# Earlier transposition of the second batch's input in the opening of the Q/K projection, with a new PSUM bank map for the transposes

A Trainium2 kernel in raw Bass, reviewed for correctness before it was run.

## The reference

~~~python
import numpy as np
import jax
import jax.numpy as jnp
def _softmax(x, axis=-1):
    return jax.nn.softmax(x, axis=axis)
def _gelu(x):
    return jax.nn.gelu(x, approximate=True)
def _silu(x):
    return jax.nn.silu(x)
def _sigmoid(x):
    return jax.nn.sigmoid(x)
def _layernorm(x, axis=-1, eps=1e-05):
    m = jnp.mean(x, axis=axis, keepdims=True)
    v = jnp.var(x, axis=axis, keepdims=True)
    return (x - m) / jnp.sqrt(v + eps)
def _scatter_add(tgt, idx, src, axis=0):
    return tgt.at[idx].add(src)
def _segment_sum(src, seg, n):
    return jax.ops.segment_sum(src, seg, n)
kernel_name = 'mk_sandwich_d1_jaxref_r8_c21502'
def setup_inputs(seed: int=0):
    np.random.seed(seed)
    _w = jnp.asarray
    def _L0_attn_setup():
        import jax, jax.numpy as jnp
        import numpy as np
        Q_DIM = 512
        N_HEADS = 32
        HEAD_DIM = 128
        INNER = N_HEADS * HEAD_DIM
        EPS = 1e-06
        def rms_norm(x, w):
            xf = x.astype(jnp.float32)
            var = jnp.mean(xf * xf, axis=-1, keepdims=True)
            return (w.astype(jnp.float32) * xf * jax.lax.rsqrt(var + EPS)).astype(x.dtype)
        key = jax.random.key(seed)
        ks = jax.random.split(key, 12)
        s = 1.0 / np.sqrt(Q_DIM)
        return {'hidden_states': jax.random.normal(ks[0], (2, 256, Q_DIM), dtype=jnp.float32), 'Wq': jax.random.normal(ks[1], (Q_DIM, INNER), dtype=jnp.float32) * s, 'bq': jnp.zeros((INNER,), dtype=jnp.float32), 'Wk': jax.random.normal(ks[2], (Q_DIM, INNER), dtype=jnp.float32) * s, 'bk': jnp.zeros((INNER,), dtype=jnp.float32), 'Wv': jax.random.normal(ks[3], (Q_DIM, INNER), dtype=jnp.float32) * s, 'bv': jnp.zeros((INNER,), dtype=jnp.float32), 'Wo': jax.random.normal(ks[4], (INNER, Q_DIM), dtype=jnp.float32) * s, 'bo': jnp.zeros((Q_DIM,), dtype=jnp.float32), 'gq': jnp.ones((INNER,), dtype=jnp.float32), 'gk': jnp.ones((INNER,), dtype=jnp.float32)}
    _L0_attn_in = _L0_attn_setup()
    def _L0_ffn_setup():
        import jax, jax.numpy as jnp
        import numpy as np
        MAX_THRESHOLD = 1.0 / 8.0
        SCALING = 32.0 / 16.0
        key = jax.random.key(seed)
        ks = jax.random.split(key, 8)
        B_, S, D, O, E, R = (4, 256, 512, 512, 8, 16)
        sd = 1.0 / np.sqrt(D)
        return {'x': jax.random.normal(ks[0], (B_, S, D), jnp.float32), 'W_base': jax.random.normal(ks[1], (O, D), jnp.float32) * sd, 'b_base': jax.random.normal(ks[2], (O,), jnp.float32) * 0.01, 'W_gate': jax.random.normal(ks[3], (E, D), jnp.float32) * sd, 'W_thr': jax.random.normal(ks[4], (1, D), jnp.float32) * sd, 'b_thr': jax.random.normal(ks[5], (1,), jnp.float32) * 0.01, 'A': jax.random.normal(ks[6], (E, R, D), jnp.float32) * sd, 'B': jax.random.normal(ks[7], (O,), jnp.float32)[None, :, None] * jnp.zeros((E, O, R), jnp.float32) + jax.random.normal(jax.random.fold_in(key, 7), (E, O, R), jnp.float32) * (1.0 / np.sqrt(R))}
    _L0_ffn_in = _L0_ffn_setup()
    _d = {'L0_attn_hidden_states': _L0_attn_in['hidden_states'], 'L0_attn_Wq': _L0_attn_in['Wq'], 'L0_attn_bq': _L0_attn_in['bq'], 'L0_attn_Wk': _L0_attn_in['Wk'], 'L0_attn_bk': _L0_attn_in['bk'], 'L0_attn_Wv': _L0_attn_in['Wv'], 'L0_attn_bv': _L0_attn_in['bv'], 'L0_attn_Wo': _L0_attn_in['Wo'], 'L0_attn_bo': _L0_attn_in['bo'], 'L0_attn_gq': _L0_attn_in['gq'], 'L0_attn_gk': _L0_attn_in['gk'], 'L0_ffn_W_base': _L0_ffn_in['W_base'], 'L0_ffn_b_base': _L0_ffn_in['b_base'], 'L0_ffn_W_gate': _L0_ffn_in['W_gate'], 'L0_ffn_W_thr': _L0_ffn_in['W_thr'], 'L0_ffn_b_thr': _L0_ffn_in['b_thr'], 'L0_ffn_A': _L0_ffn_in['A'], 'L0_ffn_B': _L0_ffn_in['B']}
    _x0 = _d['L0_attn_hidden_states']
    _d['L0_attn_hidden_states'] = jax.random.normal(jax.random.fold_in(jax.random.key(seed), 1), (2, 512, 512), dtype=_x0.dtype)
    del _x0
    return _d
def reference(L0_attn_hidden_states, L0_attn_Wq, L0_attn_bq, L0_attn_Wk, L0_attn_bk, L0_attn_Wv, L0_attn_bv, L0_attn_Wo, L0_attn_bo, L0_attn_gq, L0_attn_gk, L0_ffn_W_base, L0_ffn_b_base, L0_ffn_W_gate, L0_ffn_W_thr, L0_ffn_b_thr, L0_ffn_A, L0_ffn_B):
    def _L0_attn_ref(hidden_states, Wq, bq, Wk, bk, Wv, bv, Wo, bo, gq, gk):
        import jax, jax.numpy as jnp
        import numpy as np
        Q_DIM = 512
        N_HEADS = 32
        HEAD_DIM = 128
        INNER = N_HEADS * HEAD_DIM
        EPS = 1e-06
        def rms_norm(x, w):
            xf = x.astype(jnp.float32)
            var = jnp.mean(xf * xf, axis=-1, keepdims=True)
            return (w.astype(jnp.float32) * xf * jax.lax.rsqrt(var + EPS)).astype(x.dtype)
        B, S, _ = hidden_states.shape
        q = hidden_states @ Wq + bq
        k = hidden_states @ Wk + bk
        v = hidden_states @ Wv + bv
        q = rms_norm(q, gq)
        k = rms_norm(k, gk)
        q = q.reshape(B, S, N_HEADS, HEAD_DIM).transpose(0, 2, 1, 3)
        k = k.reshape(B, S, N_HEADS, HEAD_DIM).transpose(0, 2, 1, 3)
        v = v.reshape(B, S, N_HEADS, HEAD_DIM).transpose(0, 2, 1, 3)
        scale = 1.0 / np.sqrt(HEAD_DIM)
        attn = jnp.einsum('bhqd,bhkd->bhqk', q.astype(jnp.float32), k.astype(jnp.float32)) * scale
        attn = jax.nn.softmax(attn, axis=-1)
        out = jnp.einsum('bhqk,bhkd->bhqd', attn, v.astype(jnp.float32))
        out = out.transpose(0, 2, 1, 3).reshape(B, S, INNER).astype(hidden_states.dtype)
        return out @ Wo + bo
    def _L0_ffn_ref(x, W_base, b_base, W_gate, W_thr, b_thr, A, B):
        import jax, jax.numpy as jnp
        import numpy as np
        MAX_THRESHOLD = 1.0 / 8.0
        SCALING = 32.0 / 16.0
        base = jnp.einsum('bsd,od->bso', x, W_base) + b_base
        D = x.shape[-1]
        xf = x.reshape(-1, D)
        gate_logits = jax.nn.softmax(xf @ W_gate.T, axis=-1)
        thresholds = jax.nn.sigmoid(xf @ W_thr.T + b_thr) * MAX_THRESHOLD
        adapted = gate_logits - thresholds
        selected = (adapted >= 0).astype(x.dtype)
        weights = adapted * selected
        wsum = jnp.sum(weights, axis=-1, keepdims=True)
        wsum = jnp.where(wsum == 0, jnp.ones_like(wsum), wsum)
        weights = weights / wsum
        h = jnp.einsum('nd,erd->ner', xf, A)
        moe = jnp.einsum('ner,ne,eor->no', h, weights, B) * SCALING
        out = base + moe.reshape(base.shape)
        return out
    x = L0_attn_hidden_states
    x = x + _layernorm(_L0_attn_ref(_layernorm(x, axis=-1), L0_attn_Wq, L0_attn_bq, L0_attn_Wk, L0_attn_bk, L0_attn_Wv, L0_attn_bv, L0_attn_Wo, L0_attn_bo, L0_attn_gq, L0_attn_gk), axis=-1)
    x = x + _layernorm(_L0_ffn_ref(_layernorm(x, axis=-1), L0_ffn_W_base, L0_ffn_b_base, L0_ffn_W_gate, L0_ffn_W_thr, L0_ffn_b_thr, L0_ffn_A, L0_ffn_B), axis=-1)
    return x
_drawn_inputs = setup_inputs
def setup_inputs(seed=0):
    import zlib
    import numpy as np
    out = dict(_drawn_inputs(seed))
    spreads = {'L0_attn_bq': (0.0, 0.1),
     'L0_attn_bk': (0.0, 0.8),
     'L0_attn_bv': (0.0, 0.1),
     'L0_attn_bo': (0.0, 0.1),
     'L0_attn_gq': (1.0, 0.2),
     'L0_attn_gk': (1.0, 0.2)}
    factors = {'L0_ffn_b_base': 8.0}
    for name, (base, spread) in spreads.items():
        noise = np.random.default_rng([zlib.crc32(name.encode()), seed]).standard_normal(out[name].shape)
        drawn = base * np.exp(spread * noise) if base else spread * noise
        out[name] = jnp.asarray(drawn.astype(out[name].dtype))
    for name, factor in factors.items():
        out[name] = (out[name] * factor).astype(out[name].dtype)
    return out
~~~

## The kernel before

This version passed the check below.

Parts that the change does not touch are left out, as marked.

~~~python
from contextlib import ExitStack
import concourse.bass as bass
from concourse import mybir
F32 = mybir.dt.float32
F32R = mybir.dt.float32r
ALU = mybir.AluOpType
ACT = mybir.ActivationFunctionType
AX = mybir.AxisListType
P = 128
def build(nc, x, w_qk, w_v, w_o, tables, bo, w_base, w_in, b_t, b_base, b_thr, out):
    NT = x.shape[0]
    D = x.shape[2]
    C = D // P
    HEADS = w_qk.shape[0]
    INNER = HEADS * P
    PAIRS = HEADS // 2
    TB = NT // 2
    S = TB * P
    TOK = NT * P
    E = 8
    R = P // E
    IN = P + E + 1
    WIDE = 2 * P
    LN_EPS, RMS_EPS = 1e-5, 1e-6
    SCORE_SCALE = float(P) ** -0.5
    assert C == TB == 4 and S == 512
    BY_BATCH = [(par, g) for b in range(2) for par in range(2) for g in (2 * b, 2 * b + 1)]
    q_k_scratch = nc.dram_tensor("q_k_scratch", [HEADS, P, 2, TOK], F32, kind="Internal").ap()
    with ExitStack() as ctx:
        def sb(name, shape, dt=F32, stack=ctx):
            return stack.enter_context(nc.sbuf_tensor(name, shape, dt))
        def sem(name):
            return ctx.enter_context(nc.semaphore(name))
        ps = ctx.enter_context(nc.psum_tensor("ps", [P, 8, 512], F32))
        SCORE, TRANS, WORK = 0, 4, 6
        LAST_TRANS = (4, 5, 0, 1)
        Z = ((4, 5, 6, 7), (7, 2, 3, 6))
        HIDDEN = (2, 0)
        BASE = ((0, 1, 4, 5), (4, 5, 6, 7))
        HW = (6, 2)
        y = sb("y", [P, NT, D])
        xh = sb("xh", [P, C, TOK], F32R)
        xl = sb("xl", [P, C, TOK], F32R)
        ident = sb("ident", [P, P])
        ones = sb("ones", [P, P])
        tab = sb("tab", [P, 5, HEADS])
        wv_stage = sb("wv_stage", [P, C, 2 * P])
        wv_hi = sb("wv_hi", [P, 2, C, 2 * P], F32R)
        wv_lo = sb("wv_lo", [P, 2, C, 2 * P], F32R)
        wo_stage = sb("wo_stage", [P, 2, D])
        wb_stage = sb("wb_stage", [P, C, D])
        in_stage = sb("in_stage", [P, w_in.shape[1]])
        in_hi = sb("in_hi", [P, w_in.shape[1]], F32R)
        in_lo = sb("in_lo", [P, w_in.shape[1]], F32R)
        bt_stage = sb("bt_stage", [P, D])
        thr_bias = sb("thr_bias", [P, 1])
        stats = sb("stats", [P, 4, NT, 6])
        mv = sb("mv", [P, 4, NT, 2])
        var_eps = sb("var_eps", [P, 4, NT])
        rstd = sb("rstd", [P, 4, NT])
        nmr = sb("nmr", [P, 4, NT])
        sq_eps = sb("sq_eps", [P, 2 * NT])
        q_k_bias = sb("q_k_bias", [P, 2, 2])
        v_bias = sb("v_bias", [P, 2, 1])
        minus_half = sb("minus_half", [P, 2 * NT])
        rms = sb("rms", [P, 2 * NT])
        neg_max = sb("neg_max", [P, 2, TB])
        row_sum = sb("row_sum", [P, 2, TB])
        row_inv = sb("row_inv", [P, 2, TB])
        with ExitStack() as a_only:
            wa_stage = sb("wa_stage", [P, 2, 2, C, P], F32, a_only)
            wa_hi = sb("wa_hi", [P, 2, 2, C, P], F32R, a_only)
            wa_lo = sb("wa_lo", [P, 2, 2, C, P], F32R, a_only)
            qk_out = sb("qk_out", [P, 2, 2, TOK], F32, a_only)
            squares = sb("squares", [P, 2, 2, TOK], F32, a_only)
            acc = sb("acc", [P, 2, TOK], F32, a_only)
        vh = sb("vh", [P, NT, 2 * P], F32R)
        vl = sb("vl", [P, NT, 2 * P], F32R)
        oth = sb("oth", [P, 2, TOK], F32R)
        otl = sb("otl", [P, 2, TOK], F32R)
        pth = sb("pth", [P, TB, S], F32R)
        ptl = sb("ptl", [P, TB, S], F32R)
        wo_hi = sb("wo_hi", [P, 2, 2, D], F32R)
        wo_lo = sb("wo_lo", [P, 2, 2, D], F32R)
        qk_in = sb("qk_in", [P, 4, 2, S])
        qk_hi = sb("qk_hi", [P, 2, 2, S], F32R)
        qk_lo = sb("qk_lo", [P, 2, 2, S], F32R)
        rms_row = sb("rms_row", [P, 2, TOK])
        prob = sb("prob", [P, TB, S])
        def factors(b, w):
            return rms_row[:, w, b * S:(b + 1) * S]
        wb_hi = wv_hi[:, :, :, :].rearrange("p a c n -> p (a c n)").rearrange("p (c n) -> p c n", c=C)
# ... lines 93 to 113 left out
        x_turned = sem("x_turned")
        xh_ready = sem("xh_ready")
        xl_ready = sem("xl_ready")
        wa_loaded = [sem("wa_loaded0"), sem("wa_loaded1")]
# ... lines 118 to 121 left out
        sq_ready = sem("sq_ready")
        qk_out_ready = sem("qk_out_ready")
        acc_ready = sem("acc_ready")
        stored = [sem("stored0"), sem("stored1")]
# ... lines 126 to 184 left out
        def _(sp):
# ... lines 186 to 200 left out
            def phase_a(i, by_batch=False, last=False):
                for par in range(2):
                    if not last:
                        sp.wait_ge(wa_lo_ready, 2 * i + par + 1)
                        load_wa(2 * i + 2 + par, par)
                    sp.wait_ge(qk_out_ready, 8 * i + (6 + 2 * par if by_batch else 4 * par + 4))
                    sp.dma_start(q_k_scratch[bass.ds(2 * i + par, 1)].rearrange("a p w n -> p (a w) n"),
                                 qk_out[:, par]).then_inc(stored[par], 16)
# ... lines 209 to 254 left out
        def _(pool):
            pool.memset(ident[:, :], 0.0).then_inc(const_ready, 1)
            pool.memset(ones[:, :], 1.0).then_inc(const_ready, 1)
            pool.memset(minus_half[:, :], -0.5).then_inc(const_ready, 1)
            pool.wait_ge(const_ready, 3)
            pool.affine_select(out=ident[:, :], in_=ident[:, :], compare_op=ALU.not_equal, fill=1.0,
                               base=0, pattern=[[-1, P]], channel_multiplier=1).then_inc(const_ready, 1)
            roots = [0]
# ... lines 263 to 294 left out
            def add_squares(pos):
                par, g = BY_BATCH[pos]
                w, cols = g % 2, slice(g // 2 * S, (g // 2 + 1) * S)
                pool.wait_ge(acc_ready, 2 * HEADS if pos < 2 else 2 * HEADS + pos - 1)
                pool.wait_ge(sq_ready, 8 * (PAIRS - 1) + pos + 1)
                pool.tensor_tensor(acc[:, w, cols], acc[:, w, cols], squares[:, par, w, cols],
                                   ALU.add).then_inc(acc_ready, 1)
            def rms_roots(b):
                cols = slice(NT * b, NT * b + NT)
                inverse_root(rms[:, cols], sq_eps[:, cols], rms_ready)
            def scale_qk(p, s):
                b = s // 2
# ... lines 307 to 328 left out
            prepare_qk(0, 2, 2)
            split_wo(0, 0, 0)
            split_wo(0, 0, 1)
            prepare_qk(0, 3, 3)
            split_wv(1, 1, 0)
            split_wv(1, 1, 2)
            def pair_steps(p, par, last=False):
                for s in range(4):
                    prepare_qk(p + 1, s, 4 * p + 4 + s)
                    if s < 2:
                        split_wo(p + 1, 1 - par, s)
                    elif not last:
                        split_wv(p + 2, par, 2 * (s - 2))
            with pool.Fori(0, (PAIRS - 2) // 2) as i:
                pair_steps(2 * i, 0)
                pair_steps(2 * i + 1, 1)
            pair_steps(PAIRS - 2, 0, last=True)
            pool.wait_ge(ffn_hi_ready, 3)
            pool.tensor_tensor(wb_lo, wb_stage[:, :, :], f32(wb_hi), ALU.subtract).then_inc(ffn_lo_ready, 1)
            pool.tensor_tensor(in_lo[:, :], in_stage[:, :], f32(in_hi[:, :]), ALU.subtract).then_inc(ffn_lo_ready, 1)
            pool.tensor_tensor(bt_lo, bt_stage[:, :], f32(bt_hi), ALU.subtract).then_inc(ffn_lo_ready, 1)
            def add_x(b):
                for t in range(TB * b + 1, TB * b + TB, 2):
                    pool.wait_ge(y_normed, t - b)
                    pool.tensor_tensor(y[:, t, :], y[:, t, :], x_again[:, t, :], ALU.add).then_inc(x_added, 1)
            def add_ffn(t):
                pool.wait_ge(ffn_normed, t + 1)
                pool.tensor_tensor(y[:, t, :], y[:, t, :], x_again[:, t, :], ALU.add).then_inc(out_ready[0], 1)
            ln_roots(1, 0, TB)
            pool.wait_ge(x_reloaded, 16 * NT)
            add_x(0)
            ln_roots(2, 0, TB)
            ln_roots(1, TB, TB)
            add_x(1)
            ln_roots(2, TB, TB)
            ln_roots(3, 0, TB)
            add_ffn(0)
            add_ffn(2)
            for t in range(TB, NT):
                ln_roots(3, t, 1)
                if t == TB + 1:
                    add_ffn(TB)
        @block.scalar
        def _(act):
            def split_wa(par, count):
                act.wait_ge(wa_loaded[par], count)
                act.activation(wa_hi[:, par], wa_stage[:, par], ACT.Copy).then_inc(wa_hi_ready, 1)
            def norm_x(b):
                act.wait_ge(nmr_ready, b + 1)
                for t in range(TB * b, TB * b + TB, 2):
                    act.activation(y[:, t, :], y[:, t, :], ACT.Identity, bias=nmr[:, 0, t:t + 1],
                                   scale=rstd[:, 0, t:t + 1]).then_inc(x_normed[0], 1)
            def high_x(b):
                for t in range(TB * b, TB * b + TB):
                    act.wait_ge(x_turned, t + 1)
                    act.activation(xh[:, :, t * P:(t + 1) * P],
                                   ps[:, t, :].rearrange("p (c n) -> p c n", c=C), ACT.Copy).then_inc(xh_ready, 1)
            norm_x(0)
            split_wa(0, 16)
            high_x(0)
            split_wa(1, 16)
            act.wait_ge(tab_loaded, 16)
            norm_x(1)
            def bias_columns(h, par):
                act.activation(q_k_bias[:, par, :], tab[:, 0:2, bass.ds(h, 1)].rearrange(
                    "p w a -> p (w a)"), ACT.Copy).then_inc(bias_ready, 1)
            def square(par, g, count):
                w, b = g % 2, g // 2
                act.wait_ge(qk_product, count)
                act.activation(squares[:, par, w, b * S:(b + 1) * S], ps[:, 4 * par + g, :],
                               ACT.Square, bias=q_k_bias[:, par, w:w + 1]).then_inc(sq_ready, 1)
            bias_columns(0, 0)
            bias_columns(1, 1)
            act.wait_ge(bias_ready, 2)
            for pos, (par, g) in enumerate(BY_BATCH):
                square(par, g, pos + 1)
                if pos == 3:
                    high_x(1)
                if pos == 5:
                    split_wa(0, 32)
            def phase_a(i):
                for par in range(2):
                    split_wa(1 - par, 16 * (i + 1 + par))
                    bias_columns(2 * i + par, par)
                    act.wait_ge(bias_ready, 2 * i + par + 1)
                    act.wait_ge(acc_ready, 4 * i + 2 * par + 2)
                    for g in range(4):
                        square(par, g, 8 * i + 4 * par + g + 1)
            def split_wv(pair, slot, c):
                act.activation(wv_hi[:, slot, c:c + 2, :], wv_stage[:, c:c + 2, :],
                               ACT.Copy).then_inc(wv_hi_ready, 1)
            def split_wo(pair, slot, h):
                act.activation(wo_hi[:, slot, h, :], wo_stage[:, h, :], ACT.Copy).then_inc(wo_hi_ready, 1)
            with act.Fori(1, PAIRS - 1) as i:
                phase_a(i)
            act.wait_ge(wv_loaded, 16)
            split_wv(0, 0, 0)
            split_wv(0, 0, 2)
            split_wa(1, 16 * PAIRS)
            for pos, (par, g) in enumerate(BY_BATCH[0:7]):
                if pos == 0 or pos == 2:
                    act.wait_ge(acc_ready, 2 * HEADS - 2 + pos)
                    bias_columns(HEADS - 2 + par, par)
                    act.wait_ge(bias_ready, HEADS - 1 + par)
                square(par, g, 8 * (PAIRS - 1) + pos + 1)
            def evacuate_v(item, tile, bank):
                act.wait_ge(v_product, item)
                act.activation(vh[:, tile:tile + 2, :], ps[:, bank, :].rearrange("p (t n) -> p t n", t=2),
                               ACT.Copy).then_inc(vh_ready, 1)
            def prepare_qk(s, m):
                act.wait_ge(qk_scaled, m + 1)
                act.activation(qk_hi[:, s % 2], qk_in[:, s], ACT.Copy).then_inc(qk_hi_ready, 1)
            def spread(b, banks):
                for w in range(2):
                    act.wait_ge(rms_spread, 2 * b + w + 1)
                    act.activation(factors(b, w), ps[:, banks[w], :],
                                   ACT.Copy).then_inc(rms_row_ready, 1)
            spread(0, (4, 5))
            square(*BY_BATCH[7], 8 * PAIRS)
            prepare_qk(0, 0)
            evacuate_v(1, 0, 1)
            evacuate_v(2, 2, WORK + 1)
            prepare_qk(1, 1)
            act.wait_ge(stored[0], 16 * PAIRS)
            act.wait_ge(stored[1], 16 * PAIRS)
            def evacuate_o(s, n, bank=WORK + 1):
                act.wait_ge(o_product, n + 1)
                sl, b = s % 2, s // 2
                act.activation(oth[:, sl, b * S:(b + 1) * S], ps[:, bank, :], ACT.Identity,
                               bias=v_bias[:, sl, :]).then_inc(oth_ready, 1)
            def exponentials(n, sl, i):
                act.wait_ge(max_ready, 4 * n + i + 1)
                act.activation(prob[:, i, :], ps[:, SCORE + i, :], ACT.Exp, bias=neg_max[:, sl, i:i + 1],
                               accum_out=row_sum[:, sl, i:i + 1]).then_inc(exp_ready, 1)
            def high_pt(n, i, bank=None):
                act.wait_ge(pt_product, 4 * n + i + 1)
                act.activation(pth[:, :, i * P:(i + 1) * P],
                               ps[:, TRANS + i % 2 if bank is None else bank, :].rearrange("p (k q) -> p k q", k=TB),
                               ACT.Copy).then_inc(pth_ready, 1)
            def v_bias_column(h, sl, n):
                act.activation(v_bias[:, sl, :], tab[:, 4, bass.ds(h, 1)], ACT.Copy).then_inc(bias_ready, 1)
                act.wait_ge(bias_ready, HEADS + n + 1)
            def step(p, s, weights, first=False):
# ... lines 472 to 521 left out
            def ffn_weights():
                act.wait_ge(ffn_loaded, 16 * 4)
                act.activation(wb_hi, wb_stage[:, :, :], ACT.Copy).then_inc(ffn_hi_ready, 1)
                act.activation(in_hi[:, :], in_stage[:, :], ACT.Copy).then_inc(ffn_hi_ready, 1)
                act.activation(bt_hi, bt_stage[:, :], ACT.Copy).then_inc(ffn_hi_ready, 1)
            def norm_y(b):
                act.wait_ge(nmr_ready, 3 + 2 * b)
# ... lines 529 to 539 left out
            def high_z(b, tiles):
                for t in (TB * b + k for k in tiles):
                    act.wait_ge(z_turned, t + 1)
                    act.activation(xh[:, :, t * P:(t + 1) * P],
                                   ps[:, Z[b][t % TB], :].rearrange("p (c n) -> p c n", c=C),
                                   ACT.Copy).then_inc(zh_ready, 1)
            def gate_exps(b):
                gb = slice(TB * b, TB * b + TB)
                act.wait_ge(gate_in, 2 * b + 1)
                act.activation(g_e[:, gb, :], g_e[:, gb, :], ACT.Exp).then_inc(gate_exp, 1)
                act.wait_ge(gate_in, 2 * b + 2)
                act.activation(g_s[:, 1, gb], g_s[:, 0, gb], ACT.Exp, scale=-1.0).then_inc(gate_exp, 1)
            def high_hw(b):
                act.wait_ge(hw_turned, b + 1)
                act.activation(hw_hi[:, b, :], ps[:, HW[b], :], ACT.Copy).then_inc(hw_hi_ready, 1)
            def norm_ffn(t, count):
                act.wait_ge(nmr_ready, count)
                act.activation(x_again[:, t, :], x_again[:, t, :], ACT.Identity, bias=nmr[:, 3, t:t + 1],
                               scale=rstd[:, 3, t:t + 1]).then_inc(ffn_normed, 1)
            N = 4 * PAIRS - 2
            evacuate_o(1, N - 1)
            for i in range(TB):
                exponentials(N, 0, i)
            ffn_weights()
            v_bias_column(HEADS - 2, 0, N)
            v_bias_column(HEADS - 1, 1, N + 1)
            high_pt(N, 0)
            high_pt(N, 1)
            exponentials(N + 1, 1, 0)
            exponentials(N + 1, 1, 1)
            high_pt(N, 2)
            high_pt(N, 3)
            exponentials(N + 1, 1, 2)
            exponentials(N + 1, 1, 3)
            for i in range(TB):
                high_pt(N + 1, i, LAST_TRANS[i])
            evacuate_o(2, N)
            evacuate_o(3, N + 1, bank=WORK)
            norm_y(0)
            make_z(0)
            high_z(0, range(TB))
            norm_y(1)
            gate_exps(0)
            make_z(1)
            high_hw(0)
            high_z(1, range(TB))
            for t in range(TB):
                norm_ffn(t, 7)
            gate_exps(1)
            high_hw(1)
            for t in range(TB, NT):
                norm_ffn(t, t + 4)
        @block.tensor
        def _(pe):
            def three(outp, lhs, rhs, first, last):
                pe.matmul(outp, lhs[0], rhs[0], start=first, stop=False)
                pe.matmul(outp, lhs[0], rhs[1], start=False, stop=False)
                return pe.matmul(outp, lhs[1], rhs[0], start=False, stop=last)
            pe.wait_ge(const_ready, 4)
            def turn_x(b):
                for t in range(TB * b, TB * b + TB):
                    pe.wait_ge(x_normed[t % 2], t // 2 + 1)
                    for c in range(C):
                        ins = pe.transpose(ps[:, t, c * P:(c + 1) * P], y[:, t, c * P:(c + 1) * P], ident[:, :])
                    ins.then_inc(x_turned, 1)
            def q_or_k(par, g):
                w, b = g % 2, g // 2
                cols = slice(b * S, (b + 1) * S)
                for c in range(C):
                    ins = three(ps[:, 4 * par + g, :], (wa_hi[:, par, w, c], wa_lo[:, par, w, c]),
                                (xh[:, c, cols], xl[:, c, cols]), c == 0, c == C - 1)
                ins.then_inc(qk_product, 1)
            turn_x(0)
            pe.wait_ge(xl_ready, TB)
            for pos, (par, g) in enumerate(BY_BATCH):
                if pos == 0 or pos == 2:
                    pe.wait_ge(wa_lo_ready, par + 1)
                if pos == 4:
                    pe.wait_ge(qk_out_ready, 4)
                    turn_x(1)
                    pe.wait_ge(xl_ready, NT)
                q_or_k(par, g)
            def phase_a(i):
                for par in range(2):
                    pe.wait_ge(wa_lo_ready, 2 * i + par + 1)
                    for g in range(4):
                        q_or_k(par, g)
            with pe.Fori(1, PAIRS - 1) as i:
                phase_a(i)
            def v_item(slot, tile, bank):
                for k in range(2):
                    cols = slice((tile + k) * P, (tile + k + 1) * P)
                    for c in range(C):
                        ins = three(ps[:, bank, 2 * P * k:2 * P * (k + 1)], (xh[:, c, cols], xl[:, c, cols]),
                                    (wv_hi[:, slot, c], wv_lo[:, slot, c]), c == 0, c == C - 1)
                ins.then_inc(v_product, 1)
            def column_sums(b, bank):
                for w in range(2):
                    for t in range(TB):
                        col = NT * b + TB * w + t
                        tok = slice((TB * b + t) * P, (TB * b + t + 1) * P)
                        ins = pe.matmul(ps[:, bank, col:col + 1], acc[:, w, tok], ones[:, 0:1],
                                        start=True, stop=True)
                ins.then_inc(col_sums, 1)
            def spread(b, banks):
                for w in range(2):
                    pe.wait_ge(diag_ready, 2 * b + w + 1)
                    pe.matmul(ps[:, banks[w], :], ones[:, :], factors(b, w),
                              start=True, stop=True).then_inc(rms_spread, 1)
            done = 8 * (PAIRS - 1)
            for pos, (par, g) in enumerate(BY_BATCH):
                if pos == 0 or pos == 2:
                    pe.wait_ge(wa_lo_ready, HEADS - 1 + par)
                q_or_k(par, g)
                if pos == 4:
                    pe.wait_ge(acc_ready, 2 * HEADS + 4)
                    pe.wait_ge(qk_out_ready, done + 4)
                    column_sums(0, 0)
                if pos == 6:
                    spread(0, (4, 5))
            pe.wait_ge(wv_lo_ready, 2)
            v_item(0, 0, 1)
            pe.wait_ge(acc_ready, 2 * HEADS + 8)
            pe.wait_ge(qk_out_ready, done + 8)
            column_sums(1, 2)
            v_item(0, 2, WORK + 1)
            pe.wait_ge(var_ready, 4)
            pe.wait_ge(rms_row_ready, 2)
            pe.wait_ge(vl_ready, 1)
            def y_item(slot, tile, bank):
                cols = slice(tile * P, (tile + 1) * P)
                for h in range(2):
                    ins = three(ps[:, bank, :], (oth[:, h, cols], otl[:, h, cols]),
                                (wo_hi[:, slot, h, :], wo_lo[:, slot, h, :]), h == 0, h == 1)
                ins.then_inc(y_product, 1)
            def scores(n, sl):
                for i in range(TB):
# ... lines 677 to 679 left out
            def turn_probs(n, i, bank=None):
# ... lines 681 to 685 left out
                for k in range(TB):
                    ins = pe.transpose(ps[:, bank, k * P:(k + 1) * P],
                                       prob[:, i, k * P:(k + 1) * P], ident[:, :])
                ins.then_inc(pt_product, 1)
            def attend(n, sl, b, bank):
                d = slice(sl * P, (sl + 1) * P)
                for half in range(2):
                    pe.wait_ge(ptl_ready, 4 * n + 2 * half + 2)
                    cols = slice(half * 2 * P, (half + 1) * 2 * P)
                    for k in range(TB):
                        ins = three(ps[:, bank, cols], (vh[:, TB * b + k, d], vl[:, TB * b + k, d]),
                                    (pth[:, k, cols], ptl[:, k, cols]), k == 0, k == TB - 1)
                ins.then_inc(o_product, 1)
            def step(p, s, par, y_items=2, first=False):
                n = 4 * p + s
# ... lines 701 to 741 left out
            N = 4 * PAIRS - 2
# ... lines 743 to 766 left out
            def turn_z(b, tiles):
                for k in tiles:
                    pe.wait_ge(z_ready[k % 2], 2 * b + k // 2 + 1)
                    for c in range(C):
                        ins = pe.transpose(ps[:, Z[b][k], c * P:(c + 1) * P],
                                           z[:, k, c * P:(c + 1) * P], ident[:, :])
                    ins.then_inc(z_turned, 1)
            def hidden(b):
                for k in range(TB):
                    t = TB * b + k
                    pe.wait_ge(zl_ready, t + 1)
                    cols = slice(t * P, (t + 1) * P)
                    half = slice(WIDE * (k % 2), WIDE * (k % 2 + 1))
                    for c in range(C):
                        rhs = slice(c * IN, c * IN + WIDE)
                        ins = three(ps[:, HIDDEN[b] + k // 2, half], (xh[:, c, cols], xl[:, c, cols]),
                                    (in_hi[:, rhs], in_lo[:, rhs]), c == 0, c == C - 1)
                ins.then_inc(hidden_ready, 1)
            def base(b, k):
                cols = slice((TB * b + k) * P, (TB * b + k + 1) * P)
                for c in range(C):
                    three(ps[:, BASE[b][k], :], (xh[:, c, cols], xl[:, c, cols]),
                          (wb_hi[:, c, :], wb_lo[:, c, :]), c == 0, False)
            def turn_hw(b):
                pe.wait_ge(hw_ready, b + 1)
                for k in range(TB):
                    ins = pe.transpose(ps[:, HW[b], k * P:(k + 1) * P], hw[:, b, k * P:(k + 1) * P], ident[:, :])
                ins.then_inc(hw_turned, 1)
            def experts(b, k):
                pe.wait_ge(hw_lo_ready, b + 1)
                cols = slice(k * P, (k + 1) * P)
                three(ps[:, BASE[b][k], :], (hw_hi[:, b, cols], hw_lo[:, b, cols]), (bt_hi, bt_lo),
                      False, True).then_inc(ffn_product, 1)
            turn_z(0, range(TB))
# ... lines 801 to 813 left out
            for k in range(3):
                base(1, k)
            turn_hw(1)
            for k in range(3):
                experts(1, k)
            base(1, 3)
            experts(1, 3)
        @block.vector
        def _(dve):
            links, measured, roots = [0], [0], [0]
            def link(ins):
                links[0] += 1
                ins.then_inc(chain, 1)
                dve.wait_ge(chain, links[0])
            def tile_stats(src, stage, t):
                dve.bn_stats(stats[:, stage, t, :], src[:, t, :]).then_inc(stats_ready, 1)
            def tile_moments(stage, t):
                measured[0] += 1
                dve.wait_ge(stats_ready, measured[0])
                dve.bn_aggr(mv[:, stage, t, :], stats[:, stage, t, :]).then_inc(mv_ready, 1)
            def moments(src, stage, tiles, before=None):
                for j, t in enumerate(tiles):
                    if before:
                        before(t)
                    tile_stats(src, stage, t)
                    if j:
                        tile_moments(stage, tiles[j - 1])
                tile_moments(stage, tiles[-1])
            def variances(stage, t, k):
                tiles = slice(t, t + k)
                dve.wait_ge(mv_ready, measured[0])
                dve.tensor_scalar(var_eps[:, stage, tiles], mv[:, stage, tiles, 1], LN_EPS, None,
                                  ALU.add).then_inc(var_ready, 1)
            def wait_roots():
                roots[0] += 1
                dve.wait_ge(rstd_ready, roots[0])
            def offsets(stage, t, k):
                tiles = slice(t, t + k)
                wait_roots()
                dve.scalar_tensor_tensor(out=nmr[:, stage, tiles], in0=mv[:, stage, tiles, 0], scalar=-1.0,
                                         in1=rstd[:, stage, tiles], op0=ALU.mult,
                                         op1=ALU.mult).then_inc(nmr_ready, 1)
            def low_wa(par):
                dve.tensor_tensor(wa_lo[:, par], wa_stage[:, par], f32(wa_hi[:, par]),
                                  ALU.subtract).then_inc(wa_lo_ready, 1)
            def norm_x(b):
                moments(y, 0, range(TB * b, TB * b + TB), before=lambda t: dve.wait_ge(x_loaded[t], 16))
                variances(0, TB * b, TB)
                offsets(0, TB * b, TB)
                for t in range(TB * b + 1, TB * b + TB, 2):
                    dve.tensor_scalar(y[:, t, :], y[:, t, :], mv[:, 0, t, 0:1], rstd[:, 0, t:t + 1],
                                      ALU.subtract, ALU.mult).then_inc(x_normed[1], 1)
            def low_x(b):
                for t in range(TB * b, TB * b + TB):
                    dve.wait_ge(xh_ready, t + 1)
                    cols = slice(t * P, (t + 1) * P)
                    dve.tensor_tensor(xl[:, :, cols], ps[:, t, :].rearrange("p (c n) -> p c n", c=C),
                                      f32(xh[:, :, cols]), ALU.subtract).then_inc(xl_ready, 1)
            norm_x(0)
            dve.wait_ge(wa_hi_ready, 1)
            low_wa(0)
            low_x(0)
            dve.wait_ge(wa_hi_ready, 2)
            low_wa(1)
            norm_x(1)
            dve.wait_ge(tab_loaded, 16)
            def store_qk(par, g, h, count):
                w, b = g % 2, g // 2
                dve.wait_ge(sq_ready, count)
                dve.tensor_scalar(qk_out[:, par, w, b * S:(b + 1) * S], ps[:, 4 * par + g, :],
                                  tab[:, w, bass.ds(h, 1)], tab[:, 2 + w, bass.ds(h, 1)],
                                  ALU.add, ALU.mult).then_inc(qk_out_ready, 1)
            for pos, (par, g) in enumerate(BY_BATCH):
                store_qk(par, g, par, pos + 1)
                if pos == 3:
                    low_x(1)
                if pos == 5:
                    dve.wait_ge(wa_hi_ready, 3)
                    low_wa(0)
            def phase_a(i):
                for par in range(2):
                    h = 2 * i + par
                    dve.wait_ge(wa_hi_ready, h + 2)
                    low_wa(1 - par)
                    dve.wait_ge(stored[par], 16 * i)
                    for g in range(4):
                        store_qk(par, g, h, 4 * h + g + 1)
            with dve.Fori(1, PAIRS - 1) as i:
                phase_a(i)
            def mean_squares(b, bank):
                cols = slice(NT * b, NT * b + NT)
                dve.wait_ge(col_sums, b + 1)
                dve.tensor_scalar(sq_eps[:, cols], ps[:, bank, cols], 1.0 / INNER, RMS_EPS,
                                  ALU.mult, ALU.add).then_inc(var_ready, 1)
            def diagonals(b):
                dve.wait_ge(rms_ready, b + 1)
                for w in range(2):
                    for k in range(TB):
                        col = NT * b + TB * w + k
                        ins = dve.tensor_scalar(factors(b, w)[:, k * P:(k + 1) * P], ident[:, :],
                                                rms[:, col:col + 1], 1.0 if w else SCORE_SCALE,
                                                ALU.mult, ALU.mult)
                    ins.then_inc(diag_ready, 1)
            dve.wait_ge(wa_hi_ready, HEADS)
            low_wa(1)
            for pos, (par, g) in enumerate(BY_BATCH):
                if pos == 0 or pos == 2:
                    dve.wait_ge(stored[par], 16 * (PAIRS - 1))
                store_qk(par, g, HEADS - 2 + par, 8 * (PAIRS - 1) + pos + 1)
                if pos == 4:
                    mean_squares(0, 0)
                    diagonals(0)
            def split_v(item, tile, bank):
                dve.wait_ge(vh_ready, item)
                dve.tensor_tensor(vl[:, tile:tile + 2, :], ps[:, bank, :].rearrange("p (t n) -> p t n", t=2),
                                  f32(vh[:, tile:tile + 2, :]), ALU.subtract).then_inc(vl_ready, 1)
            split_v(1, 0, 1)
            mean_squares(1, 2)
            diagonals(1)
            split_v(2, 2, WORK + 1)
            dve.wait_ge(y_set, 16 * NT)
            dve.sem_inc(y_added, 2)
            def add_y(count, tile, bank):
                dve.wait_ge(y_product, count)
                return dve.tensor_tensor(y[:, tile, :], y[:, tile, :], ps[:, bank, :], ALU.add)
            def evacuate_o(h, s, n, bank=WORK + 1):
                sl, b = s % 2, s // 2
                cols = slice(b * S, (b + 1) * S)
                dve.wait_ge(oth_ready, n + 1)
                dve.scalar_tensor_tensor(out=otl[:, sl, cols], in0=ps[:, bank, :],
                                         scalar=tab[:, 4, bass.ds(h, 1)], in1=f32(oth[:, sl, cols]),
                                         op0=ALU.add, op1=ALU.subtract).then_inc(otl_ready, 1)
            def maximum(n, sl, i):
# ... lines 947 to 1006 left out
            def low_z(k, b):
                t = TB * b + k
                dve.wait_ge(zh_ready, t + 1)
                cols = slice(t * P, (t + 1) * P)
                dve.tensor_tensor(xl[:, :, cols], ps[:, Z[b][k], :].rearrange("p (c n) -> p c n", c=C),
                                  f32(xh[:, :, cols]), ALU.subtract).then_inc(zl_ready, 1)
            def both(b):
                return ps[:, HIDDEN[b]:HIDDEN[b] + 2, :].rearrange("p j (i n) -> p (j i) n", n=WIDE)
# ... lines 1015 to 1054 left out
            N = 4 * PAIRS - 2
# ... lines 1056 to 1137 left out
def kernel(L0_attn_hidden_states, L0_attn_Wq, L0_attn_bq, L0_attn_Wk, L0_attn_bk, L0_attn_Wv, L0_attn_bv,
# ... lines 1139 to 1144 left out
    D, C = x.shape[-1], x.shape[-1] // P
# ... lines 1146 to 1175 left out
    aps = [nc.dram_tensor(name, a.shape, mybir.dt.from_np(a.dtype), kind="ExternalInput").ap()
           for name, a in arrays.items()]
    out = nc.dram_tensor("out", arrays["x"].shape, F32, kind="ExternalOutput").ap()
# ... lines 1179 to 1182 left out
~~~

## The change

The change starts the second batch's transposes one product earlier, so that the high/low split of `xh` and `xl` on ScalarE and VectorE overlaps the fourth Q/K product instead of stalling TensorE. A table `X` sends tiles 4 to 7 to banks 2, 3, 6 and 7, which the first four products do not use, and the wait on `qk_out_ready` before `turn_x(1)` goes away. ScalarE also splits the first weight block before it normalises the first batch, to fill the time spent waiting for the statistics.

~~~diff
--- before.py
+++ after.py
@@ -32,8 +32,9 @@
         def sem(name):
             return ctx.enter_context(nc.semaphore(name))
         ps = ctx.enter_context(nc.psum_tensor("ps", [P, 8, 512], F32))
         SCORE, TRANS, WORK = 0, 4, 6
+        X = (0, 1, 2, 3, 2, 3, 6, 7)
         LAST_TRANS = (4, 5, 0, 1)
         Z = ((4, 5, 6, 7), (7, 2, 3, 6))
         HIDDEN = (2, 0)
         BASE = ((0, 1, 4, 5), (4, 5, 6, 7))
@@ -381,11 +382,11 @@
             def high_x(b):
                 for t in range(TB * b, TB * b + TB):
                     act.wait_ge(x_turned, t + 1)
                     act.activation(xh[:, :, t * P:(t + 1) * P],
-                                   ps[:, t, :].rearrange("p (c n) -> p c n", c=C), ACT.Copy).then_inc(xh_ready, 1)
+                                   ps[:, X[t], :].rearrange("p (c n) -> p c n", c=C), ACT.Copy).then_inc(xh_ready, 1)
+            split_wa(0, 16)
             norm_x(0)
-            split_wa(0, 16)
             high_x(0)
             split_wa(1, 16)
             act.wait_ge(tab_loaded, 16)
             norm_x(1)
@@ -401,9 +402,9 @@
             bias_columns(1, 1)
             act.wait_ge(bias_ready, 2)
             for pos, (par, g) in enumerate(BY_BATCH):
                 square(par, g, pos + 1)
-                if pos == 3:
+                if pos == 2:
                     high_x(1)
                 if pos == 5:
                     split_wa(0, 32)
             def phase_a(i):
@@ -599,9 +600,9 @@
             def turn_x(b):
                 for t in range(TB * b, TB * b + TB):
                     pe.wait_ge(x_normed[t % 2], t // 2 + 1)
                     for c in range(C):
-                        ins = pe.transpose(ps[:, t, c * P:(c + 1) * P], y[:, t, c * P:(c + 1) * P], ident[:, :])
+                        ins = pe.transpose(ps[:, X[t], c * P:(c + 1) * P], y[:, t, c * P:(c + 1) * P], ident[:, :])
                     ins.then_inc(x_turned, 1)
             def q_or_k(par, g):
                 w, b = g % 2, g // 2
                 cols = slice(b * S, (b + 1) * S)
@@ -613,11 +614,11 @@
             pe.wait_ge(xl_ready, TB)
             for pos, (par, g) in enumerate(BY_BATCH):
                 if pos == 0 or pos == 2:
                     pe.wait_ge(wa_lo_ready, par + 1)
+                if pos == 3:
+                    turn_x(1)
                 if pos == 4:
-                    pe.wait_ge(qk_out_ready, 4)
-                    turn_x(1)
                     pe.wait_ge(xl_ready, NT)
                 q_or_k(par, g)
             def phase_a(i):
                 for par in range(2):
@@ -866,9 +867,9 @@
             def low_x(b):
                 for t in range(TB * b, TB * b + TB):
                     dve.wait_ge(xh_ready, t + 1)
                     cols = slice(t * P, (t + 1) * P)
-                    dve.tensor_tensor(xl[:, :, cols], ps[:, t, :].rearrange("p (c n) -> p c n", c=C),
+                    dve.tensor_tensor(xl[:, :, cols], ps[:, X[t], :].rearrange("p (c n) -> p c n", c=C),
                                       f32(xh[:, :, cols]), ALU.subtract).then_inc(xl_ready, 1)
             norm_x(0)
             dve.wait_ge(wa_hi_ready, 1)
             low_wa(0)
@@ -884,9 +885,9 @@
                                   tab[:, w, bass.ds(h, 1)], tab[:, 2 + w, bass.ds(h, 1)],
                                   ALU.add, ALU.mult).then_inc(qk_out_ready, 1)
             for pos, (par, g) in enumerate(BY_BATCH):
                 store_qk(par, g, par, pos + 1)
-                if pos == 3:
+                if pos == 2:
                     low_x(1)
                 if pos == 5:
                     dve.wait_ge(wa_hi_ready, 3)
                     low_wa(0)
~~~

## The check

The check is the build for the chip, then a run in the instruction-level simulator with its race detector on. The run must end, and the outputs must be finite and agree with the reference within bounds. The ways it can end:

A. it passes
B. a data race: two accesses to the same memory (SBUF, PSUM or DRAM) that nothing orders, a PSUM bank conflict among them
C. a semaphore race: a wait that different increments can meet, or an increment or clear that is not ordered with a wait and can change what the wait sees
D. deadlock or hang: instructions wait on each other for ever, whether the build finds the cycle, the simulator stops, or the run times out
E. NaN or inf turns up in an output or on the way
F. wrong values: finite, but they differ from the reference by more than the check allows
G. a read of memory that was never written or still holds another tile's data, or an access out of bounds
H. the build refuses the kernel: no space, an operand or instruction that the hardware rules do not allow, or a check of the builder such as low-precision accumulation
I. the chip stops the program with an error

## The review, before the run

**PSUM banks, the main risk.** `BY_BATCH` runs (0,0) (0,1) (1,0) (1,1) (0,2) (0,3) (1,2) (1,3). With bank `4 * par + g`, the products land in banks 0, 1, 4, 5, 2, 3, 6, 7.

`turn_x(1)` now runs before the product at position 3 and writes banks 2, 3, 6, 7.
- Banks 2 and 3 were last used by `turn_x(0)`. ScalarE and VectorE finished reading them before `pe.wait_ge(xl_ready, TB)` passed, since `low_x` itself waits on `xh_ready`.
- Banks 6 and 7 have no earlier user.
- Meanwhile `square` and `store_qk` of positions 0 to 2 read banks 0, 1 and 4, and position 3 writes bank 5. All are disjoint from the transposes. The Trainium skill's PSUM page makes bank and quadrant the unit of collision, and no bank is shared here.

Position 4 writes bank 2 after `pe.wait_ge(xl_ready, NT)`. That count of 8 needs all eight `low_x` reads, each after its `high_x` read, so banks 2, 3, 6 and 7 are free for positions 4 to 7.

**The removed wait.** `pe.wait_ge(qk_out_ready, 4)` protected banks 4 and 5, which the old `turn_x(1)` overwrote. The new map avoids both. Their next writer is `phase_a(1)` with par 1, behind `wa_lo_ready >= 4`. VectorE makes that increment in its loop, after all eight opening `store_qk` calls. Banks 0 to 3 are next written behind `wa_lo_ready >= 3`, made after `store_qk` of position 5. Banks 2 and 3 already relied on that edge before the change.

**Deadlock.** The three engines agree on the order.
- ScalarE: `square` 0 to 2, `high_x(1)`, `square` 3.
- VectorE: `store_qk` 0 to 2, `low_x(1)`, `store_qk` 3.
- TensorE: products 0 to 2, `turn_x(1)`, product 3, wait `xl_ready` 8, product 4.

`high_x(1)` needs `x_turned` 5 to 8, which TensorE gives before product 3. `square` 3 needs `qk_product` 4, which waits on nothing from `high_x`. `turn_x(1)` needs `x_normed[0]` and `x_normed[1]` up to 4, and both `norm_x(1)` calls precede the squares and stores. Had `high_x(1)` stayed after position 3, the order would still complete; no cycle appears either way.

**SBUF overlap, new in this version.** `high_x(1)` and `low_x(1)` write columns 512 to 1023 of `xh` and `xl` while product 3 reads columns 0 to 511. The strided regions interleave but share no byte. The passing version already let ScalarE write `xh` tile t+1 while VectorE read tile t in the same layout, so the detector resolves such strides.

**`split_wa(0, 16)` first.** It waits only on the first weight DMA and writes `wa_hi[:, 0]`, which has no earlier user. `wa_hi_ready` still counts 1, 2, 3 in the order the waits expect. The reload of `wa_stage[:, 0]` waits for `wa_lo_ready` 1, which follows this split. It would hang only if the first load waited for normalised x. The opening SP lines are not shown, but such a dependency is implausible.

**Counts.** `x_turned`, `xh_ready` and `xl_ready` each still reach 8, and `sq_ready` and `qk_out_ready` still reach 8 in position order. SP's thresholds of 6 and 8 for the first two stores keep their meaning. Each of these semaphores has one producing engine.

**Indices and numerics.** `X[t]` appears in the transpose, the high copy and the low subtraction alike, and all its entries lie within the eight banks. The arithmetic is unchanged. Each product group begins with `start=True`, so stale transpose data in its bank is overwritten.

**Least trusted place:** the reuse of banks 2, 3, 6 and 7 around `turn_x(1)` without the old wait. The two `xl_ready` waits close it.

Chances: A 92%, B 3%, C 1%, D 2%, E 0.3%, F 1%, G 0.3%, H 0.3%, I 0.1%.

Forecast: A

## The result

The version passed the check.

## Which parts matter

Each of these was run through the same check:

- the change without its part at lines 385 to 387 (from `ps[:, t, :].rearrange("p (c n) -> p c n", c=C), ACT.Copy).then_inc(xh_`) of the kernel before: failed with a data race ("PsumBankConflict: PSUM bank conflict (core 0): DVE READ(ps) and the earlier Activation READ(ps) both use PSUM bank 4, partitions 0-31, and nothing orders them: the earlier instruction is Activation instruction #16 and engine DVE is only synchronized with Activation instructions through #15. Two engines may not access one 2048-byte PSUM bank within the same 32-partition quadrant at the same time, reads included and whether or not their bytes overlap (here partitions 0-127 on Activation and 0-127 on DVE): the bank is one single-ported RAM per partition and")
- the change without its part at lines 617 to 619 (from `if pos == 4:`) of the kernel before: deadlocked ("DeadlockException: Deadlock detected! / simulate(): machine quiescent with 27 timeline(s) still parked — deadlock: /   core 0 I-1452: parked on SemWait { wait: SyncWait { sync_type: semaphore, id: 128, ant_name: Some("qk_out_ready"), wait_mode: sem_ge_imm, wait_value: Some(4), wait_reg: None }, receive_overhead_ns: 12 }")

## Why

**Bank map.** With bank `4 * par + g`, the eight opening products take banks 0, 1, 4, 5, 2, 3, 6, 7. `X = (0, 1, 2, 3, 2, 3, 6, 7)` puts tiles 4 to 7 in banks 2, 3, 6 and 7, which the first four products never touch. Banks 2 and 3 still held `turn_x(0)` output, but `pe.wait_ge(xl_ready, TB)` passes only after the four `low_x(0)` reads, and each of those follows its `high_x` read through `xh_ready`.

The map is needed on TensorE, where with the old banks `turn_x(1)` could overwrite product 2 in bank 4 before it is read, and product 3 could overwrite tile 5 in bank 5 (not run). It is needed for the readers too: ScalarE now runs `high_x(1)` straight after `square` of position 2, while VectorE may still be in `store_qk` of position 2, which reads bank 4. The first run shows the readers' half. With the hunk holding `high_x` undone, tile 4 is read from bank 4, although `turn_x` put it in bank 2, and the tool reports "DVE READ(ps) and the earlier Activation READ(ps) both use PSUM bank 4".

Without counting waits, the printed ScalarE code gives two `norm_x(0)`, one `split_wa`, four `high_x(0)`, one `split_wa`, two `norm_x(1)`, two `bias_columns` and three squares. That makes fifteen, so #16 is tile 4 of `high_x(1)` and #15 is the third square, which is exactly what `store_qk` waits for. No semaphore separates the two reads; only the different bank does.

**Removed wait.** `pe.wait_ge(qk_out_ready, 4)` kept the old transposes off banks 4 and 5. Ahead of `turn_x(1)` it also had to go for progress, as the second run shows, which put both back at position 4. There the order is:
- TensorE: product 3, the wait for 4, `turn_x(1)`.
- VectorE: `store_qk` of positions 0 to 2, `low_x(1)`, `store_qk` of position 3.
- ScalarE: `square` of positions 0 to 2, `high_x(1)`, `square` of position 3.

TensorE waits for the fourth `qk_out_ready`, which VectorE gives only after `low_x(1)`. That waits for `xh_ready` 5 from `high_x(1)`, which waits for `x_turned` 5, and `turn_x(1)` stands behind TensorE's own wait. The tool names the `qk_out_ready` wait for 4; the rest of the cycle is read from the code.

In the passing order `turn_x(1)` precedes product 3, and its own waits are on `x_normed` alone.

**Banks 2, 3, 6 and 7 afterwards.** `if pos == 4:` keeps `pe.wait_ge(xl_ready, NT)`. Its count of 8 needs all four `low_x(1)` reads, so products 4 to 7 cannot write a bank that is still being split. The same wait makes batch 1's `xh` and `xl` complete before they are used. Dropping it would expose bank 2 and columns 512 to 1023 (not run).

**First loop trip.** Banks 0 to 3 are rewritten behind `wa_lo_ready` 3, made after `store_qk` of position 5. Banks 4 to 7 wait for 4, made after all eight stores. The removed wait played no part in this.

**New SBUF overlap.** Product 3 reads columns 0 to 511 of `xh` and `xl` while batch 1's columns are being written. The bytes are disjoint, and the detector accepted it.

**Not settled.** The first run undid the order of `split_wa(0, 16)` and `norm_x(0)` together with the bank index, so it says nothing about that order alone. The second run undid the move of `turn_x(1)` together with the removal of the wait; that the wait is what closes the cycle is read from the code. Leaving out the `X[t]` in `turn_x` or `low_x`, or either move from `pos == 3` to `pos == 2`, is not run. The opening SP lines are left out, so it is the pass, not the printed code, that shows that the first weight load does not wait on ScalarE's `norm_x(0)`.

## On a chip

The pass shows ordering and values in the simulator; whether the earlier transposes save time on a chip rests on nothing shown. The Trainium skill's PSUM page says the chip does not arbitrate when two engines use one bank and quadrant but raises an error and may return wrong data, so a run on a chip relies on the same bank separation that the detector accepted here.

## The review in hindsight

The forecast was right. The deciding step was the bank list: squares and stores of positions 0 to 2 read banks 0, 1 and 4, product 3 writes bank 5, and "All are disjoint from the transposes." The first left-out run fails on bank 4, the collision that this list rules out. The three-engine order that the review wrote down is also what keeps the version from hanging.

One question was left unasked, though the forecast did not depend on it. The review says the removed wait "protected banks 4 and 5" and then argues only that it is no longer needed. It did not ask what would happen if the wait had stayed ahead of `turn_x(1)`. VectorE's order in its own deadlock section, `low_x(1)` before `store_qk` of position 3, already shows that a fourth `qk_out_ready` cannot arrive before `turn_x(1)`. So removing the wait from ahead of `turn_x(1)` was required for progress, as the second run shows. The remark that `high_x(1)` could have stayed after position 3 concerns ScalarE alone; it agrees with the code and is not run.

## What to carry to other kernels

When work moves ahead of a loop position on several engines, write each engine's order side by side and check every remaining wait against it. A wait that was only a guard can close a cycle once its producer has moved behind a consumer of what the waiting engine does next. When a wait is replaced by a different bank choice, list the banks each engine may be using at that moment, reads included, because two engines reading one bank and quadrant already conflict, and check that every user of the moved tile takes the same bank index.
